# A change to a kernel

A Trainium2 kernel in raw Bass. Each change is traced through the code before it is run; then its result is given, and at the end why.

## The inputs

From the reference program:

~~~python
kernel_name = 'mk_gnn_preln_d4_gnn_r16_d17c29'
~~~

The reference program's inputs, by name, type and shape:

~~~text
x: float32 [6250, 256]
src: int32 [106250]
dst: int32 [106250]
edge_type_8: int32 [106250]
L0_gnn_Wq: float32 [256, 256]
L0_gnn_bq: float32 [256]
L0_gnn_Wk: float32 [256, 256]
L0_gnn_bk: float32 [256]
L0_gnn_Wv: float32 [256, 256]
L0_gnn_bv: float32 [256]
L1_gnn_W_in: float32 [256, 256]
L1_gnn_b_in: float32 [256]
L1_gnn_W_out: float32 [256, 256]
L1_gnn_b_out: float32 [256]
L1_gnn_W_ih: float32 [768, 512]
L1_gnn_b_ih: float32 [768]
L1_gnn_W_hh: float32 [768, 256]
L1_gnn_b_hh: float32 [768]
L2_gnn_weight: float32 [8, 256, 256]
L2_gnn_sl_w: float32 [256, 256]
L2_gnn_sl_b: float32 [256]
L3_gnn_W: float32 [256, 256]
L3_gnn_att_src: float32 [8, 32]
L3_gnn_att_dst: float32 [8, 32]
L3_gnn_bias: float32 [256]
L3_gnn_gamma: float32 [256]
L3_gnn_beta: float32 [256]
~~~

## The kernel

This version passes the check below. Parts that the changes do not touch are left out, as marked.

~~~python
from contextlib import ExitStack
import numpy as np
import concourse.bass as bass
from concourse import mybir
F32, I32, U8, BF16 = mybir.dt.float32, mybir.dt.int32, mybir.dt.uint8, mybir.dt.bfloat16
ALU, ACT, AX = mybir.AluOpType, mybir.ActivationFunctionType, mybir.AxisListType
DVE = mybir.EngineType.DVE
PE = mybir.EngineType.PE
P = 128
N, D, HEADS, DH, RELS, EDGES = 6250, 256, 8, 32, 8, 106250
TILES = 50
NP = TILES * P
COLS = 16 * -(-EDGES // (16 * P))
SLOTS = 880
GROUP = 8
RING = 16
ITERS = SLOTS // RING
# ... lines 18 to 20 left out
BIG = 1e38
# ... lines 22 to 25 left out
assert P * COLS + (TILES - 1) * (P - 1) < (SLOTS + 1) * P and SLOTS % RING == 0
class Chain:
# ... lines 28 to 39 left out
    def step(self, ins):
        ins.then_inc(self.sem, 1)
        self.n += 1
        return self.n
    def wait(self, n=None):
        self.eng.wait_ge(self.sem, self.base + (self.n if n is None else n))
    def then(self, ins):
        self.step(ins)
        self.wait()
# ... lines 49 to 51 left out
def build(nc, ctx, a, out):
# ... lines 53 to 58 left out
    def tile_rows(table, t, width=None):
        return table[bass.ds(t * P, P), :] if width is None else table[bass.ds(t * P, P), 0:width]
# ... lines 61 to 71 left out
    rows = sb("rows", [P, RING, ROW])
    oh = sb("oh", [P, 2, GROUP, P])
# ... lines 74 to 86 left out
    last = sb("last", [P, SLOTS])
# ... lines 88 to 96 left out
    idx = sb("idx", [P, RING], I32)
    idx2 = sb("idx2", [P, RING], I32)
    rdeg = sb("rdeg", [P, TILES])
    small = sb("small", [P, 64])
    psum = ctx.enter_context(nc.psum_tensor("psum", [P, 8, 512], F32))
    stage = sem("stage")
    ring = [sem(f"ring{b}") for b in range(RING)]
# ... lines 104 to 110 left out
    def prev(i, p, n=2):
        return n * i + p + 1
# ... lines 113 to 118 left out
    KEYS, EROWS = 1024, P * COLS // 1024
# ... lines 120 to 128 left out
    MASKS = 4
    mask = [kh[0:EROWS, 8 * KEYS + k * KEYS // 2:8 * KEYS + (k + 1) * KEYS // 2].bitcast(BF16) for k in range(MASKS)]
    PROWS = P - EROWS
# ... lines 132 to 157 left out
    def const_sync(sp):
        for to, name in ((u_dst, "dst"), (u_src, "src"), (u_typ, "typ")):
            sp.dma_start(to, a[name].rearrange("p c -> (p c)").rearrange("(r k) -> r k", k=KEYS)).then_inc(loaded, 16)
# ... lines 161 to 163 left out
    def const_gpsimd(pool):
        g = nc.gpsimd
        for b in range(RING):
            pool.dma_start(oh[:, 0, b, 0:8] if b < GROUP else oh[:, 1, b - GROUP, 0:8],
# ... lines 168 to 191 left out
        for b in range(RING):
# ... lines 193 to 197 left out
    def merge(c, to, of, d, flip=False, hi=None):
        v = nc.vector
        lo, hi = blocks(of, d)[:, :, 0], blocks(of, d)[:, :, 1] if hi is None else hi
        to_lo, to_hi = blocks(to, d)[:, :, 0], blocks(to, d)[:, :, 1]
        c.step(v.tensor_tensor(to_lo, lo, hi[:, :, ::-1] if flip else hi, ALU.min))
        c.then(v.tensor_tensor(to_hi, hi, lo[:, :, ::-1] if flip else lo, ALU.max))
# ... lines 204 to 207 left out
    def const_vector(dve):
# ... lines 209 to 240 left out
        c.then(v.tensor_tensor(idle, iota_row[0:PROWS, :].unsqueeze(1).to_broadcast([PROWS, PBLK, P]),
                               pad_f.unsqueeze(2).to_broadcast([PROWS, PBLK, P]), ALU.is_ge))
        c.step(v.tensor_scalar(idle_i, idle, 63.0, None, ALU.mult))
        c.then(v.tensor_copy(pads, tile1_pad_i.unsqueeze(2).to_broadcast([PROWS, PBLK, P])))
# ... lines 245 to 254 left out
        for k in range(FIRST_K + 1, LAST_K + 1):
# ... lines 256 to 260 left out
            merge(c, keys[1 - at], ps_cols(0), 1 << m, hi=upper(0, 1 << m))
# ... lines 262 to 267 left out
            merge(c, keys[1 - at], ps_cols(1), KEYS // 2, hi=upper(1, KEYS // 2))
# ... lines 269 to 273 left out
    def const_scalar(act):
        for m in range(PHASES):
            for half, d in enumerate((1 << m, KEYS // 2)):
                act.wait_ge(cols_turned, 2 * m + half + 1)
                nc.scalar.copy(upper(half, d), blocks(ps_cols(half), d)[:, :, 1]).then_inc(upper_kept, 1)
    SORTED = (sum(range(1, FIRST_K + 1)) + sum(range(FIRST_K + 1, LAST_K + 1)) + PHASES) % 2
    def const_tensor(pe):
        t = nc.tensor
        pe.wait_ge(consts, 11)
        for n in range(TILES - 1):
            pe.wait_ge(mask_ready, n + 1)
            for b in range(PBLK):
                mm = t.matmul(psum[:, 4, n:n + 1], mask[n % MASKS][:, b * P:(b + 1) * P], one_b[0:EROWS],
                              start=b == 0, stop=b == PBLK - 1)
            mm.then_inc(mask_used, 1)
        pe.wait_ge(cnt_ready, 1)
        by_row = tcount.rearrange("p (r b) -> p r b", b=PBLK)
        for b in range(PBLK):
            mm = t.matmul(psum[0:PROWS, 5, b:b + 1], by_row[:, :, b], ones[:, 0:1], start=True, stop=True)
        mm.then_inc(pads_ps, 1)
        at = sum(range(1, FIRST_K + 1)) % 2
        for m in range(PHASES):
            for half, stages in enumerate((1, m + 1)):
                at = (at + stages) % 2
                pe.wait_ge(cols_ready, 2 * m + half + 1)
                for b in range(PBLK):
                    mm = t.transpose(ps_cols(half)[:, b * P:(b + 1) * P], keys[at][:, b * P:(b + 1) * P], ident[:, :])
                mm.then_inc(cols_turned, 1)
# ... lines 302 to 326 left out
    def reload_vector(dve):
# ... lines 328 to 348 left out
        c.then(v.tensor_copy(last[:, :].rearrange("p (g s) -> p g s", s=GROUP), by_slot(6)))
    def reload_tensor(pe):
        def turn_blocks(bank, of):
            for s in range(GROUP):
                mm = nc.tensor.transpose(psum[:, bank + s // 4, (s % 4) * P:(s % 4 + 1) * P], of(s), ident[:, :])
            return mm
# ... lines 355 to 379 left out
    def tile_loop(eng, lo, step, count=None):
        def both(i, final=False):
# ... lines 382 to 390 left out
    def stream(sp, lo, table, outputs, used):
        def load(i, p):
            sp.wait_ge(used, prev(i, p))
            sp.dma_start(xb[p], tile_rows(table, 2 * (i - lo) + p)).then_inc(x_in[p], 16)
        def step(i, p, more):
            if more:
                load(i + 1, p)
            outputs(i, p)
# ... lines 399 to 418 left out
    def turn(pe, i, p):
        pe.wait_ge(norm_ready, now(i, p))
        for k in range(2):
            mm = nc.tensor.transpose(psum[:, p, k * P:(k + 1) * P], nb[p][:, k * P:(k + 1) * P], ident[:, :])
        mm.then_inc(turn_ps, 1)
# ... lines 424 to 426 left out
    def project(to, p, w, width, at, size, bias=None):
        for k in range(2):
            mm = nc.tensor.matmul(to, ht[p][:, k * P:(k + 1) * P], w[:, k * width + at:k * width + at + size],
                                  start=k == 0, stop=bias is None and k == 1)
        if bias is not None:
            mm = nc.tensor.matmul(to, ones[0:1, :], bias, start=False, stop=True)
        return mm
    def load_weights(sp, *pairs):
        for to, of in pairs:
            sp.dma_start(to, of).then_inc(weights_sem, 16)
# ... lines 437 to 451 left out
    def l0_vector(dve):
# ... lines 453 to 459 left out
        def step(i, p, ni, np_):
            if ni is not None:
                prepare(ni, np_)
            dve.wait_ge(proj_ps, now(i, p))
            nc.vector.tensor_copy(kh3[:, bass.ds(2 * i + p, 1), 0:D].rearrange("p a f -> p (a f)"),
                                  psum[:, 4 + p, 0:D]).then_inc(dve_evac, 1)
        prepare(0, 0)
        tile_loop(dve, 0, step, 2 * 3)
    def l0_scalar(act):
# ... lines 469 to 471 left out
        def step(i, p, ni, np_):
            if ni is not None:
                prepare(ni, np_)
            act.wait_ge(qv_ps, now(i, p))
            act.wait_ge(out_a[p], 16 * (i + 1))
            nc.scalar.mul(qv[p][:, 0:D], psum[:, 2 + p, 0:D], scale_q)
            nc.scalar.copy(qv[p][:, D:], psum[:, 2 + p, D:2 * D]).then_inc(a_ready, 1)
        prepare(0, 0)
        tile_loop(act, 0, step)
    def l0_tensor(pe):
        def step(i, p, ni, np_):
            pe.wait_ge(ht_ready, now(i, p))
            pe.wait_ge(a_ready, prev(i, p))
            project(psum[:, 2 + p, :], p, wts, W0, 0, 2 * D, brow[:, 0:2 * D]).then_inc(qv_ps, 1)
            if ni is not None:
                turn(pe, ni, np_)
            pe.wait_ge(dve_evac, prev(i, p))
            project(psum[:, 4 + p, 0:D], p, wts, W0, 2 * D, D, brow[:, 2 * D:3 * D]).then_inc(proj_ps, 1)
# ... lines 490 to 497 left out
    oh_ready, agg_done, acc_done = sem("oh_ready"), sem("agg_done"), sem("acc_done")
    def fetch_indices(pool, j, s0, h, table_idx):
        pool.wait_ge(ring[h * GROUP + GROUP - 1], landed(j - 1))
        nc.gpsimd.tensor_copy(idx[:, h * GROUP:(h + 1) * GROUP],
                              table_idx[:, bass.ds(s0 + h * GROUP, GROUP)]).then_inc(idx_ready, 1)
        pool.wait_ge(idx_ready, 2 * j + h + 1)
    def gather(pool, j, b, table, width):
        pool.wait_ge(agg_done, prev(j, b, RING))
        waited(pool)
        nc.gpsimd.indirect_dma_start(rows[:, b, 0:width], None, table,
                                     bass.IndirectOffsetOnAxis(idx[:, b:b + 1], 0)).then_inc(ring[b], 16)
    def slot_tiles(engine, s0, count=RING):
        _, tiles = nc.values_load_multi_w_load_instructions(
            tile_i[0:1, bass.ds(s0, count)], engines=[engine], min_val=0, max_val=TILES - 1,
# ... lines 512 to 518 stand in the diff
            ALU.is_equal).then_inc(oh_ready, 1)
    def aggregate(pe, j, b, at, width, banks=(6, 7)):
        pe.wait_ge(acc_done, now(j, b - len(banks), RING))
        nc.tensor.matmul(psum[:, banks[b % len(banks)], 0:width], oh[:, b // GROUP, b % GROUP],
                         rows[:, b, at:at + width], start=True, stop=True).then_inc(agg_done, 1)
    def accumulate(dve, j, b, tile, width, banks=(6, 7)):
        dve.wait_ge(agg_done, now(j, b, RING))
        dve.wait_ge(acc_done, now(j, b - 1, RING))
        to = acc3[:, bass.ds(tile, 1), 0:width].rearrange("p a f -> p (a f)")
        nc.vector.tensor_tensor(to, to, psum[:, banks[b % len(banks)], 0:width], ALU.add).then_inc(acc_done, 1)
    oht_ps, oht_sb, oht16_sb, wide_ready = sem("oht_ps"), sem("oht_sb"), sem("oht16_sb"), sem("wide_ready")
    key_ps, pair_used = sem("key_ps"), sem("pair_used")
    score_ready, score_ps, seg_ready = sem("score_ready"), sem("score_ps"), sem("seg_ready")
    scan_ready, back_ps, best_ready = sem("scan_ready"), sem("back_ps"), sem("best_ready")
    best_ps, max_ready, max_ps = sem("best_ps"), sem("max_ready"), sem("max_ps")
# ... lines 534 to 536 left out
    def att_place(*shape, part=P, count=2):
        size = int(np.prod(shape))
        at = att_at[0]
        att_at[0] += count * size
        assert att_at[0] <= wts.shape[1]
        return [wts[0:part, at + k * size:at + (k + 1) * size] for k in range(count)]
    att_at = [0]
    GH = GROUP * HEADS
    score = att_place(GH)
    shift = att_place(GH)
    BESTW, TOPW = GROUP * (HEADS + 1), 9 * HEADS
    best3 = att_place(3 * BESTW)
    best = [b[:, 0:BESTW] for b in best3]
    seg = att_place(P, part=GH)
    run = att_place(P, part=GH)
    pen = att_place(GROUP)
    mark = att_place(9 * HEADS + 1)
    found, ahead = att_place(9 * HEADS), att_place(9 * HEADS)
    both3 = att_place(3 * 2 * TOPW)
    top, halves = [b[:, 0:TOPW] for b in both3], [b[:, TOPW:2 * TOPW] for b in both3]
    pair2 = att_place(2 * HEADS)
    edge_half, edge_sum = att_place(2 * GH), att_place(2 * GH)
    mold = att_place(HEADS)
    alpha = att_place(HEADS)
    def hs(ap):
        return ap.rearrange("p (h s) -> p h s", s=GROUP)
    def sh(ap):
        return ap.rearrange("p (s h) -> p s h", h=HEADS)
    def one_hot_place():
        at = att_at[0]
        att_at[0] += GROUP * P
        assert att_at[0] <= wts.shape[1]
        return wts[:, at:at + GROUP * P].bitcast(BF16).rearrange("p (h g e) -> p h g e", h=2, g=GROUP)
    oh16, oht16 = one_hot_place(), one_hot_place()
# ... lines 571 to 580 stand in the diff
            step = c.then if k == 0 else (lambda ins: ins)
            last_one = step(v.tensor_tensor(rest, x, upper_half(x), ALU.subtract))
        return last_one
    def h9(ap):
# ... lines 585 to 595 stand in the diff
        hi = lo + ITERS - 1
        banks = (1, 5, 6, 7)
        def steps(step, j, final=False):
            step(j, 0, j, 1)
            step(j, 1, None if final else j + 1, 0)
        def slot(j, h):
            return (j - lo) * RING + h * GROUP
        def on_gpsimd(pool):
            for j in range(lo, lo + ITERS):
                for h in range(2):
                    fetch_indices(pool, j, (j - lo) * RING, h, src_i)
                    for b in range(h * GROUP, (h + 1) * GROUP):
                        gather(pool, j, b, table, width)
        def turn_hot(pe, j, h):
            i = j - shift_j
            pe.wait_ge(oh_ready, 2 * j + h + 1)
            pe.wait_ge(oht16_sb, now(i, h - 1))
            for b in range(GROUP):
                mm = nc.tensor.transpose(ps_turn[:, b * P:(b + 1) * P], oh16[:, h, b], ident16)
            mm.then_inc(oht_ps, 1)
        def keys_of(pe, j, h, q, tiles):
            i = j - shift_j
            pe.wait_ge(oht_sb, now(i, h))
            pe.wait_ge(pair_used, now(i, 4 * h + q - 2, 8))
            for b in range(2):
                tile = kh3[:, bass.ds(tiles[2 * q + b], 1), 0:D].rearrange("p a f -> p (a f)")
                mm = nc.tensor.matmul(ps_pair(q)[:, b * D:(b + 1) * D], oht[:, h, 2 * q + b], tile,
                                      start=True, stop=True)
            mm.then_inc(key_ps, 1)
        def turn_scores(pe, j, h):
            pe.wait_ge(score_ready, now(j - shift_j, h))
            waited(pe, "pe")
            nc.tensor.transpose(ps_score, score[h], ident[:, :]).then_inc(score_ps, 1)
        def turn_back(pe, j, h):
            pe.wait_ge(scan_ready, now(j - shift_j, h))
            waited(pe, "pe")
            nc.tensor.transpose(ps_back, run[h], ident[0:GH, 0:GH]).then_inc(back_ps, 1)
# ... lines 633 to 641 stand in the diff
            if not dot:
# ... lines 643 to 655 stand in the diff
            for s in slots:
                if s % 2 == 0:
                    pe.wait_ge(msg_ready, now(j - shift_j, 4 * h + s // 2, 8))
                aggregate(pe, j, h * GROUP + s, vat, ACCW, banks)
        def tensor_step(pe, j, h, jn, hn):
# ... lines 661 to 673 stand in the diff
            if more and not dot:
                turn_scores(pe, jn, hn)
            sums_of(pe, j, h, range(2, 4))
            if more and dot:
                keys_of(pe, jn, hn, 3, tiles)
            if more and not dot:
                turn_back(pe, jn, hn)
            sums_of(pe, j, h, range(4, 8))
            if more and dot:
                turn_scores(pe, jn, hn)
                turn_back(pe, jn, hn)
        def on_tensor(pe):
            turn_hot(pe, lo, 0)
            if dot:
# ... lines 688 to 692 left out
            for j in range(lo, hi):
                steps(lambda *a: tensor_step(pe, *a), j)
            steps(lambda *a: tensor_step(pe, *a), hi, True)
        def keep_turned(act, j, h):
            i = j - shift_j
            act.wait_ge(oht_ps, now(i, h))
            act.wait_ge(max_ps, prev(i, h))
            if dot:
                act.wait_ge(key_ps, prev(i, 4 * h + 3, 8))
                nc.scalar.copy(oht[:, h].rearrange("p g e -> p (g e)"), ps_turn).then_inc(oht_sb, 1)
            nc.scalar.copy(oht16[:, h].rearrange("p g e -> p (g e)"), ps_turn).then_inc(oht16_sb, 1)
        def widen(act, j, h):
            act.wait_ge(oh_ready, 2 * j + h + 1)
            act.wait_ge(agg_done, prev(j, h * GROUP + GROUP - 1, RING))
            nc.scalar.copy(oh[:, h].rearrange("p g e -> p (g e)"),
                           oh16[:, h].rearrange("p g e -> p (g e)")).then_inc(wide_ready, 1)
        def marks_of(act, j, h):
# ... lines 710 to 716 stand in the diff
                          -BIG).then_inc(mark_ready, 1)
        def fetch_halves(act, j, h):
            act.wait_ge(shifted, prev(j - shift_j, h))
            tiles = slot_tiles(mybir.EngineType.Activation, slot(j, h), GROUP)
            for s in range(GROUP):
                ins = nc.scalar.copy(
                    both3[h].rearrange("p (k b h s) -> p k b h s", k=3, b=2, s=GROUP + 1)[:, :, 1, :, s + 1],
                    adst_parts[:, :, bass.ds(tiles[s], 1), :].rearrange("p k a f -> p k (a f)"))
            ins.then_inc(halves_set, 1)
        def scalar_step(act, j, h, jn, hn):
            i = j - shift_j
            if not dot:
                tiles = slot_tiles(mybir.EngineType.Activation, slot(j, h), GROUP)
            if jn is not None:
                keep_turned(act, jn, hn)
# ... lines 732 to 734 left out
            nc.scalar.activation(rows[:, h * GROUP:(h + 1) * GROUP, vat + D:vat + ACCW], sh(shift[h]),
                                 ACT.Exp).then_inc(weight_ready, 1)
            if jn is not None:
                widen(act, jn, hn)
                marks_of(act, jn, hn)
                if not dot:
                    fetch_halves(act, jn, hn)
            if not dot:
                for s in range(GROUP):
                    act.wait_ge(kept, (j - lo) * RING + h * GROUP + s + 1)
                    nc.scalar.copy(m3[:, bass.ds(tiles[s], 1), :].rearrange("p a f -> p (a f)"),
                                   h9(top[h])[:, :, s + 1]).then_inc(kept, 1)
        def on_scalar(act):
            if not dot:
# ... lines 749 to 752 left out
            if not dot:
                fetch_halves(act, lo, 0)
            for j in range(lo, hi):
                steps(lambda *a: scalar_step(act, *a), j)
            steps(lambda *a: scalar_step(act, *a), hi, True)
        def group_rows(h):
            return rows[:, h * GROUP:(h + 1) * GROUP, :]
        def multiply_keys(dve, j, h, q):
            for b in range(2):
                dve.wait_ge(ring[h * GROUP + 2 * q + b], landed(j))
            dve.wait_ge(key_ps, now(j - shift_j, 4 * h + q, 8))
# ... lines 764 to 766 left out
        def sum_scores(dve, j, h):
            dve.wait_ge(pair_used, now(j - shift_j, 4 * h + 3, 8))
            nc.vector.tensor_reduce(score[h].rearrange("p (h s) -> p s h", s=GROUP),
                                    group_rows(h)[:, :, 0:D].rearrange("p s (h d) -> p s h d", h=HEADS),
                                    axis=AX.X, op=ALU.add).then_inc(score_ready, 1)
        def source_scores(dve, c, j, h):
            for b in range(GROUP):
                dve.wait_ge(ring[h * GROUP + b], landed(j))
            nc.vector.tensor_copy(score[h].rearrange("p (h s) -> p s h", s=GROUP),
                                  group_rows(h)[:, :, D:ACCW]).then_inc(score_ready, 1)
        def scan_scores(dve, c, j, h):
            i = j - shift_j
# ... lines 779 to 785 stand in the diff
            c.then(nc.vector.tensor_tensor(hs(best[h][:, 0:GH]), hs(ps_back),
                                           lastg.unsqueeze(1).to_broadcast([P, HEADS, GROUP]), ALU.mult))
            parts = [best3[h][:, k * BESTW:(k + 1) * BESTW] for k in range(3)]
            split(c, nc.vector, parts, GH).then_inc(best_ready, 1)
# ... lines 790 to 798 stand in the diff
            c.then(v.tensor_tensor_scan(ahead[h], mark[h][:, 0:9 * HEADS], found[h], -BIG, ALU.add, ALU.max))
            c.then(v.tensor_tensor_scan(top[h][:, ::-1], mark[h][:, 1:9 * HEADS + 1][:, ::-1], ahead[h][:, ::-1],
                                        -BIG, ALU.add, ALU.max))
            split(c, v, [both3[h][:, 2 * k * TOPW:(2 * k + 1) * TOPW] for k in range(3)], TOPW).then_inc(max_ready, 1)
            old, new = h9(found[h])[:, :, 0], h9(top[h])[:, :, 0]
            if not dot:
                dve.wait_ge(halves_set, 2 * (j - lo) + h + 1)
                half = h9(halves[h])[:, :, 1]
                c.step(v.tensor_tensor(pair2[h][:, 0:HEADS], old, half, ALU.add))
                c.then(v.tensor_tensor(pair2[h][:, HEADS:], new, half, ALU.add))
                c.then(v.scalar_tensor_tensor(pair2[h], pair2[h], 0.2, pair2[h], ALU.mult, ALU.max))
                old, new = pair2[h][:, 0:HEADS], pair2[h][:, HEADS:]
            v.tensor_tensor(mold[h], old, new, ALU.subtract).then_inc(fall_ready, 1)
        def shift_scores(dve, c, j, h):
# ... lines 813 to 822 stand in the diff
                                   ALU.add))
            c.then(v.tensor_tensor(sums[:, 1], part[:, :, 0], part[:, :, 1], ALU.add))
            c.then(v.scalar_tensor_tensor(edge_sum[h], edge_sum[h], 0.2, edge_sum[h], ALU.mult, ALU.max))
            v.tensor_tensor(shift[h], edge_sum[h][:, 0:GH], edge_sum[h][:, GH:], ALU.subtract).then_inc(shifted, 1)
        def lower_sums(dve, c, j, h, tile):
            v = nc.vector
            dve.wait_ge(alpha_ready, now(j - shift_j, h))
            acc0 = acc3[:, bass.ds(tile, 1), :].rearrange("p a f -> p (a f)")
            dve.wait_ge(acc_done, now(j, h * GROUP - 1, RING))
            c.step(v.tensor_tensor(acc0[:, 0:D].rearrange("p (h d) -> p h d", h=HEADS),
                                   acc0[:, 0:D].rearrange("p (h d) -> p h d", h=HEADS),
                                   alpha[h].unsqueeze(2).to_broadcast([P, HEADS, DH]), ALU.mult))
            c.step(v.tensor_tensor(acc0[:, D:ACCW], acc0[:, D:ACCW], alpha[h], ALU.mult))
        def weigh_values(dve, j, h, q):
            if q == 0:
                dve.wait_ge(weight_ready, now(j - shift_j, h))
            val = group_rows(h)[:, 2 * q:2 * q + 2, vat:vat + D].rearrange("p s (h d) -> p s h d", h=HEADS)
            wgt = group_rows(h)[:, 2 * q:2 * q + 2, vat + D:vat + ACCW]
            nc.vector.tensor_tensor(val, val, wgt.unsqueeze(3).to_broadcast([P, 2, HEADS, DH]),
                                    ALU.mult).then_inc(msg_ready, 1)
        def vector_step(dve, c, j, h, jn, hn, first=False):
            more = jn is not None
            back = 0 if first else 4
            tiles = slot_tiles(DVE, slot(j, h) - back, GROUP + back)
            def add_before(slots):
                for s in slots:
                    b = h * GROUP - 4 + s
# ... lines 850 to 858 stand in the diff
            shift_scores(dve, c, j, h)
            lower_sums(dve, c, j, h, tiles[back])
            weigh_values(dve, j, h, 0)
            if more and not dot:
                source_scores(dve, c, jn, hn)
            for q in range(1, 4):
                weigh_values(dve, j, h, q)
            c.wait()
            if dot:
                for s in range(4):
                    if more:
                        multiply_keys(dve, jn, hn, s)
# ... lines 871 to 876 stand in the diff
                add(1)
                if more:
# ... lines 879 to 884 stand in the diff
        def on_vector(dve):
            v, c = nc.vector, v_own.bind(dve)
            if dot:
                dve.wait_ge(sums_clear, 1)
            else:
                c.step(v.memset(acc[:, :], 0.0))
            for h in range(2):
                c.step(v.memset(h9(mark[h][:, 0:9 * HEADS])[:, :, 0], -BIG))
                c.step(v.memset(mark[h][:, 9 * HEADS:], -BIG))
                c.step(v.memset(best3[h][:, BESTW:], 0.0))
# ... lines 895 to 900 stand in the diff
                sum_scores(dve, lo, 0)
            else:
                source_scores(dve, c, lo, 0)
            scan_scores(dve, c, lo, 0)
            vector_step(dve, c, lo, 0, lo, 1, first=True)
            vector_step(dve, c, lo, 1, lo + 1, 0)
            for j in range(lo + 1, hi):
                steps(lambda *a: vector_step(dve, c, *a), j)
            steps(lambda *a: vector_step(dve, c, *a), hi, True)
            dve.wait_ge(acc_done, now(hi, RING - 1, RING))
# ... lines 911 to 914 left out
    def l0e_sync(sp):
        def outputs(i, p):
# ... lines 917 to 920 left out
            sp.dma_start(tile_rows(h1_tab, t),
                         kh3[:, bass.ds(t, 1), 0:D].rearrange("p a f -> p (a f)")).then_inc(out_b[p], 16)
# ... lines 923 to 926 left out
    def l0e_vector(dve):
        v, c = nc.vector, v_own.bind(dve)
        def prepare(i, p):
            total = acc3[:, bass.ds(2 * (i - TI) + p, 1), :].rearrange("p a f -> p (a f)")
# ... lines 931 to 933 left out
            c.then(v.tensor_tensor(x1b[p].rearrange("p (h d) -> p h d", h=HEADS),
                                   total[:, 0:D].rearrange("p (h d) -> p h d", h=HEADS),
                                   zinv[p].unsqueeze(2).to_broadcast([P, HEADS, DH]), ALU.mult))
# ... lines 937 to 940 left out
        def step(i, p, ni, np_):
            if ni is not None:
                prepare(ni, np_)
            normalise(dve, c, i, p, x1b)
            dve.wait_ge(norm_ready, now(i, p))
            v.tensor_scalar_max(kh3[:, bass.ds(2 * (i - TI) + p, 1), 0:D].rearrange("p a f -> p (a f)"), nb[p],
                                0.0).then_inc(b_ready, 1)
# ... lines 948 to 950 left out
    def l0e_scalar(act):
        root(act, TI, 0)
        tile_loop(act, TI, lambda i, p, ni, np_: ni is not None and root(act, ni, np_))
# ... lines 954 to 964 left out
    USES = RING // TABLES
    same = oht
    K1 = ITERS
    def l1_gpsimd(pool):
        pool.wait_ge(ones_set, 1)
        with pool.Fori(K1, K1 + ITERS) as j:
            i = j - K1
            for h in range(2):
                fetch_indices(pool, j, i * RING, h, src_i)
                for b in range(h * GROUP, (h + 1) * GROUP):
                    gather(pool, j, b, h1_tab, D)
                for b in range(h * GROUP, (h + 1) * GROUP):
                    k, n = b % TABLES, b // TABLES
                    pool.wait_ge(out_sb, now(i, b, RING))
# ... lines 979 to 981 left out
                    nc.gpsimd.indirect_dma_start(
                        src_sum[k], bass.IndirectOffsetOnAxis(idx2[:, b:b + 1], 0),
# ... lines 984 to 986 left out
    def l1_vector(dve):
# ... lines 988 to 992 left out
        with dve.Fori(K1, K1 + ITERS) as j:
            i = j - K1
            c.enter(i, 2 * (GROUP + 2))
            s0 = i * RING
            tiles = slot_tiles(DVE, s0)
            for h in range(2):
                one_hots(dve, j, s0, h)
                for q in range(2):
                    dve.wait_ge(out_ps, prev(i, h * GROUP + 4 * q + 3, RING))
                v.tensor_copy(srcb[h], src_f[:, bass.ds(s0 + h * GROUP, GROUP)]).then_inc(srcb_ready, 1)
                dve.wait_ge(srcb_ready, now(i, h))
                for q in range(2):
                    dve.wait_ge(row_ps, now(i, 2 * h + q, 4))
                    v.tensor_tensor(same[:, h, 4 * q:4 * q + 4], psum[:, q, :].rearrange("p (g e) -> p g e", g=4),
                                    srcb[h][:, 4 * q:4 * q + 4].unsqueeze(2).to_broadcast([P, 4, P]),
# ... lines 1008 to 1022 left out
        dve.wait_ge(acc_done, now(K1 + ITERS - 1, RING - 1, RING))
    def l1_scalar(act):
        act.wait_ge(ones_set, 1)
        with act.Fori(K1, K1 + ITERS) as j:
            i = j - K1
            for h in range(2):
                for q in range(2):
                    act.wait_ge(merged_ps, now(i, 2 * h + q, 4))
                    nc.scalar.copy(merged[:, h, 4 * q:4 * q + 4].rearrange("p g e -> p (g e)"),
                                   psum[:, 2 + q, :]).then_inc(merged_sb, 1)
                for b in range(h * GROUP, (h + 1) * GROUP):
                    act.wait_ge(out_ps, now(i, b, RING))
                    act.wait_ge(table_done[b % TABLES], ZEROED + 16 * ((i - 1) * USES + b // TABLES + 1))
                    nc.scalar.copy(rows[:, b, OUT_AT:OUT_AT + KHW], psum[:, 4 + b % 2, 0:KHW]).then_inc(out_sb, 1)
    def l1_tensor(pe):
        t = nc.tensor
        pe.wait_ge(ones_set, 1)
        with pe.Fori(K1, K1 + ITERS) as j:
            i = j - K1
            tiles = slot_tiles(PE, i * RING)
            for h in range(2):
                pe.wait_ge(srcb_ready, now(i, h))
                for q in range(2):
                    pe.wait_ge(same_ready, now(i, 2 * h + q - 2, 4))
                    for b in range(4):
                        mm = t.matmul(psum[:, q, b * P:(b + 1) * P],
                                      srcb[h][:, 4 * q + b:4 * q + b + 1].to_broadcast([P, P]), ident[:, :],
                                      start=True, stop=True)
                    mm.then_inc(row_ps, 1)
                pe.wait_ge(oh_ready, 2 * j + h + 1)
                for q in range(2):
                    pe.wait_ge(same_ready, now(i, 2 * h + q, 4))
                    pe.wait_ge(merged_sb, now(i, 2 * h + q - 2, 4))
                    for b in range(4):
                        mm = t.matmul(psum[:, 2 + q, b * P:(b + 1) * P], oh[:, h, 4 * q + b],
                                      same[:, h, 4 * q + b], start=True, stop=True)
                    mm.then_inc(merged_ps, 1)
                for b in range(GROUP):
# ... lines 1061 to 1063 left out
                    pe.wait_ge(out_sb, now(i, n - 2, RING))
                    tile = kh3[:, bass.ds(tiles[n], 1), :].rearrange("p a f -> p (a f)")
# ... lines 1066 to 1076 left out
    oh_flat, place[0] = oh[:, :, :, :].rearrange("p h g e -> p (h g e)"), 0
# ... lines 1078 to 1088 left out
    def gru_sync(sp):
# ... lines 1090 to 1094 left out
        def load_sums(i, p):
            sp.wait_ge(pre_ready, prev(i, p))
# ... lines 1097 to 1116 left out
    def gru_vector(dve):
        v, c = nc.vector, v_own.bind(dve)
        def prepare(i, p):
            t = 2 * i + p
            total = acc3[:, bass.ds(t, 1), :].rearrange("p a f -> p (a f)")
# ... lines 1122 to 1131 left out
            c.step(v.tensor_copy(rdeg[:, bass.ds(t, 1)], cinv[p][:, 0:1]))
            v.tensor_scalar(gin[p], total[:, 0:D], cinv[p][:, 0:1], None, ALU.mult)
            v.tensor_scalar(gout[p], part[0][:, 0:D], cinv[p][:, 1:2], None, ALU.mult)
            v.tensor_copy(gh[p], kh3[:, bass.ds(t, 1), 0:D].rearrange("p a f -> p (a f)")).then_inc(pre_ready, 1)
        def step(i, p, ni, np_):
            if ni is not None:
                prepare(ni, np_)
            dve.wait_ge(pre_ready, now(i, p))
            dve.wait_ge(gx_in[p], 16 * (i + 1))
            c.step(v.tensor_tensor(gx[p], gx[p], gh[p], ALU.add))
            dve.wait_ge(gate_sb, now(i, p))
            dve.wait_ge(cand_ps, now(i, p))
            c.then(v.tensor_tensor(gate[p][:, 0:D], gate[p][:, 0:D], psum[:, 5 + 2 * p, D:2 * D], ALU.mult))
            v.tensor_tensor(gate[p][:, 0:D], gate[p][:, 0:D], psum[:, 5 + 2 * p, 0:D], ALU.add).then_inc(new_ready, 1)
            dve.wait_ge(cand_ready, now(i, p))
            c.then(v.tensor_tensor(cand[p], cand[p], gh[p], ALU.subtract))
            c.then(v.tensor_tensor(cand[p], cand[p], gate[p][:, D:2 * D], ALU.mult))
            c.then(v.tensor_tensor(gx[p], gx[p], cand[p], ALU.add))
            dve.sem_inc(x2_ready, 1)
# ... lines 1151 to 1155 left out
    def gru_scalar(act):
        s = nc.scalar
        def turned(i, p):
            act.wait_ge(gt_ps, now(i, p))
            s.copy(gt[p], psum[:, 0, :])
            s.copy(ght[p], psum[:, 1, 0:D])
            s.copy(gind[p], psum[0:1, 1, D:2 * D]).then_inc(gt_sb, 1)
        def convolved(i, p):
            act.wait_ge(conv_ps, now(i, p))
            s.copy(gct[p], psum[:, 2 + p, :]).then_inc(conv_sb, 1)
        def step(i, p, ni, np_):
            act.wait_ge(gate_ps, now(i, p))
            s.activation(gate[p], psum[:, 4 + 2 * p, :], ACT.Sigmoid).then_inc(gate_sb, 1)
            if ni is not None:
                turned(ni, np_)
                convolved(ni, np_)
            act.wait_ge(new_ready, now(i, p))
            s.activation(cand[p], gate[p][:, 0:D], ACT.Tanh).then_inc(cand_ready, 1)
# ... lines 1174 to 1176 left out
    def gru_tensor(pe):
        t = nc.tensor
        def turn_all(i, p):
# ... lines 1180 to 1186 left out
            for w in range(2):
                mm = t.matmul(psum[0:1, 1, D + w * P:D + (w + 1) * P], cone[p][:, w:w + 1], ident[:, :],
                              start=True, stop=True)
            mm.then_inc(gt_ps, 1)
        def convolve(i, p):
            pe.wait_ge(gt_sb, now(i, p))
            pe.wait_ge(conv_sb, prev(i, p))
            for w, (wc, bc) in enumerate(((w_in, b_in), (w_out, b_out))):
                for o in range(2):
                    to = psum[:, 2 + p, (2 * w + o) * P:(2 * w + o + 1) * P]
                    for k in range(2):
                        t.matmul(to, wc[:, k * D + o * P:k * D + (o + 1) * P],
                                 gt[p][:, (2 * w + k) * P:(2 * w + k + 1) * P], start=k == 0, stop=False)
                    mm = t.matmul(to, bc[:, o * P:(o + 1) * P], gind[p][:, w * P:(w + 1) * P],
                                  start=False, stop=True)
            mm.then_inc(conv_ps, 1)
        def gates(i, p):
            bank = psum[:, 4 + 2 * p, :]
            pe.wait_ge(conv_sb, now(i, p))
            pe.wait_ge(gate_sb, prev(i, p))
# ... lines 1207 to 1213 left out
        def candidate_in(i, p):
            bank = psum[:, 5 + 2 * p, :]
            pe.wait_ge(new_ready, prev(i, p))
# ... lines 1217 to 1227 left out
        def step(i, p, ni, np_):
            gates(i, p)
            if ni is not None:
                turn_all(ni, np_)
            candidate_in(i, p)
            if ni is not None:
                convolve(ni, np_)
            candidate_hidden(i, p)
# ... lines 1236 to 1250 left out
    def rel_sync(sp):
        load_weights(sp, (wts[:, 0:2 * W2].rearrange("p (k n) -> p k n", k=2), kmajor(a["w2"], 2)),
                     (brow[:, 0:D], a["b2"]))
        def outputs(i, p):
# ... lines 1255 to 1258 left out
            sp.dma_start(hw_tab[bass.ds((2 * li + p) * P * RELS, P * RELS), :].rearrange("(n r) f -> n (r f)", r=RELS),
# ... lines 1260 to 1266 left out
    def rel_vector(dve):
# ... lines 1268 to 1274 left out
        def step(i, p, ni, np_):
            li = i - 2 * TI
            if ni is not None:
                prepare(ni, np_)
            dve.wait_ge(chunk_ps, now(li, 5 * p + 3, 10))
            dve.wait_ge(out_a[p], 16 * (i + 1))
            v.tensor_copy(hwb[p][:, 1536:2048], psum[:, 5, :]).then_inc(chunk_dve, 1)
            dve.wait_ge(chunk_dve, now(li, 2 * p, 4))
            dve.sem_inc(a_ready, 1)
            dve.wait_ge(chunk_ps, now(li, 5 * p + 4, 10))
            v.tensor_tensor(xsb[p], psum[:, 6, 0:D], xsb[p], ALU.add).then_inc(chunk_dve, 1)
            dve.wait_ge(chunk_dve, now(li, 2 * p + 1, 4))
            dve.sem_inc(b_ready, 1)
        prepare(2 * TI, 0)
        tile_loop(dve, 2 * TI, step, 2 * 4)
    def rel_scalar(act):
# ... lines 1291 to 1293 left out
        def step(i, p, ni, np_):
            li = i - 2 * TI
            act.wait_ge(out_a[p], 16 * (i + 1))
            for k, (at, size) in enumerate(CHUNKS[:ON_ACT]):
                act.wait_ge(chunk_ps, now(li, 5 * p + k, 10))
                nc.scalar.copy(hwb[p][:, at:at + size], psum[:, 2 + k, :]).then_inc(chunk_act, 1)
                if k == 1 and ni is not None:
                    prepare(ni, np_)
        prepare(2 * TI, 0)
        tile_loop(act, 2 * TI, step)
    def rel_tensor(pe):
        def step(i, p, ni, np_):
            li = i - 2 * TI
            pe.wait_ge(ht_ready, now(i - TI, p))
            for k, (at, size) in enumerate(CHUNKS):
                if k == 3 and ni is not None:
                    turn(pe, ni, np_)
                if k < ON_ACT:
                    pe.wait_ge(chunk_act, now(li, 3 * (p - 1) + k, 6))
                else:
                    pe.wait_ge(chunk_dve, now(li, 2 * (p - 1) + k - ON_ACT, 4))
                project(psum[:, 2 + k, 0:size], p, wts, W2, at, size,
                        brow[:, 0:D] if k == 4 else None).then_inc(chunk_ps, 1)
# ... lines 1317 to 1321 left out
    def l2_gpsimd(pool):
        with pool.Fori(K2, K2 + ITERS) as j:
            for h in range(2):
                fetch_indices(pool, j, (j - K2) * RING, h, rel_i)
                for b in range(h * GROUP, (h + 1) * GROUP):
                    gather(pool, j, b, hw_tab, D)
    def l2_vector(dve):
        dve.wait_ge(sums_clear, 2)
        with dve.Fori(K2, K2 + ITERS) as j:
            s0 = (j - K2) * RING
            tiles = slot_tiles(DVE, s0)
            for h in range(2):
                one_hots(dve, j, s0, h)
                for b in range(h * GROUP, (h + 1) * GROUP):
                    accumulate(dve, j, b, tiles[b], D)
        dve.wait_ge(acc_done, now(K2 + ITERS - 1, RING - 1, RING))
# ... lines 1338 to 1363 left out
    def l3_vector(dve):
        v, c = nc.vector, v_own.bind(dve)
        def prepare(i, p):
# ... lines 1367 to 1369 left out
            v.scalar_tensor_tensor(x3b[p], acc3[:, bass.ds(t, 1), 0:D].rearrange("p a f -> p (a f)"),
                                   rdeg[:, bass.ds(t, 1)], xb[p], ALU.mult, ALU.add).then_inc(x_used, 1)
# ... lines 1372 to 1376 left out
        def step(i, p, ni, np_):
            t = 2 * (i - 3 * TI) + p
            if ni is not None:
                prepare(ni, np_)
            dve.wait_ge(act_evac, now(i - 3 * TI, p))
            c.step(v.tensor_tensor(prod[p][:, 0:D], xr[p][:, 0:D], att_src, ALU.mult))
            n = c.step(v.tensor_tensor(prod[p][:, D:], xr[p][:, 0:D], att_dst, ALU.mult))
            c.wait(n - 1)
            c.step(v.tensor_reduce(xr[p][:, D:ACCW], prod[p][:, 0:D].rearrange("p (h d) -> p h d", h=HEADS),
                                   axis=AX.X, op=ALU.add))
            tgt = adst3[:, bass.ds(t, 1), :].rearrange("p a f -> p (a f)")
            c.wait(n)
            c.then(v.tensor_reduce(tgt, prod[p][:, D:].rearrange("p (h d) -> p h d", h=HEADS),
                                   axis=AX.X, op=ALU.add))
            c.then(v.tensor_tensor(aself[p], xr[p][:, D:ACCW], tgt, ALU.add))
            c.then(v.scalar_tensor_tensor(own3[:, bass.ds(t, 1), :].rearrange("p a f -> p (a f)"),
                                          aself[p], 0.2, aself[p], ALU.mult, ALU.max))
            dve.sem_inc(b_ready, 1)
        dve.wait_ge(att_in, 16)
        c.then(v.memset(mnode[:, :], -BIG))
# ... lines 1397 to 1400 left out
    def l3_scalar(act):
# ... lines 1402 to 1404 left out
        def step(i, p, ni, np_):
            act.wait_ge(proj_ps, now(i - 2 * TI, p))
            act.wait_ge(out_a[p], 16 * (i + 1))
            nc.scalar.copy(xr[p][:, 0:D], psum[:, 2 + p, 0:D]).then_inc(act_evac, 1)
            if ni is not None:
                prepare(ni, np_)
        prepare(3 * TI, 0)
        tile_loop(act, 3 * TI, step)
    def l3_tensor(pe):
        def step(i, p, ni, np_):
            pe.wait_ge(ht_ready, now(i - TI, p))
            pe.wait_ge(act_evac, prev(i - 3 * TI, p))
            project(psum[:, 2 + p, 0:D], p, wts, D, 0, D).then_inc(proj_ps, 1)
            if ni is not None:
                turn(pe, ni, np_)
# ... lines 1420 to 1439 left out
    def final_vector(dve):
# ... lines 1441 to 1454 left out
        def total_of(t, n):
            return acc3[0:n, bass.ds(t, 1), 0:D].rearrange("p a f -> p (a f)")
        def finish(tiles, i):
            for t, n, p in tiles:
                def factor(f):
                    return t8(f)[0:n, bass.ds(t, 1), :].rearrange("p a f -> p (a f)").unsqueeze(2) \
# ... lines 1461 to 1518 left out
    def final_tensor(pe):
        def rows_of(t, n, start=False, stop=False):
            pe.wait_ge(row_ready, t + 1)
            row = acc3[0:n, bass.ds(t, 1), 0:D].rearrange("p a f -> p (a f)")
            return nc.tensor.matmul(psum[:, 0, 0:D], ones[0:n, :], row, start=start, stop=stop)
        def squares_of(t, n, p, start=False, stop=False):
            pe.wait_ge(sq_ready, t + 1)
            mm = nc.tensor.matmul(psum[:, 1, 0:D], ones[0:n, :], sq[p][0:n], start=start, stop=stop)
            return mm.then_inc(var_ps if stop else sq_used, 1)
        pe.sem_inc(sq_used, 2)
        rows_of(0, P, start=True)
# ... lines 1530 to 1534 left out
        squares_of(0, P, 0, start=True)
# ... lines 1536 to 1576 left out
    def start_vector(dve):
# ... lines 1578 to 1581 left out
        give(dve, RING, acc_done)
# ... lines 1583 to 1652 left out
~~~

## The check

Each version is built for the chip and then run in the instruction-level simulator with its race detector on. The run must end, and the outputs must be finite and agree with the reference within bounds. A version can fail by a data race, a semaphore race, a deadlock, NaN or inf, wrong values, a read of memory that it has not written, or a refusal by the build. The simulator fills memory that was never written with NaN and refuses most reads of bytes that still belong to an earlier tile. The race detector takes semaphore waits and drains, with what follows from them, as order. Queue order serves between TensorE's matmuls and transposes, except in the row-tile case below; on another engine it does not order a compute instruction's write after an earlier compute instruction's read, whatever the distance. It also counts as data races, when nothing orders them, two engines on one PSUM bank and 32-partition quadrant, reads included; two matmuls from different row tiles of one tiling mode into one bank and quadrant; and two Pool instructions in which different Q7 cores both read or both write the same 16 partitions, the cores being counted from each operand's start partition. A wait on an engine's compute instruction covers its earlier compute instructions. Most reads of SBUF or PSUM bytes last written under another tensor's name are refused, padding included.

## Change 1, to the kernel above

~~~diff
--- before.py
+++ after.py
@@ -512,7 +512,8 @@
             skip_runtime_bounds_check_because="a minimum with TILES - 1 made them")
         return tiles
     def one_hots(dve, j, s0, h, to=oh):
-        dve.wait_ge(agg_done, prev(j, h * GROUP + GROUP - 1, RING))
+        if to is oh:
+            dve.wait_ge(agg_done, prev(j, h * GROUP + GROUP - 1, RING))
         nc.vector.tensor_tensor(
             to[:, h], iota_row[:, :].unsqueeze(1).to_broadcast([P, GROUP, P]),
             dl[:, bass.ds(s0 + h * GROUP, GROUP)].unsqueeze(2).to_broadcast([P, GROUP, P]),
@@ -571,10 +572,10 @@
     ident16 = att_place(P // 2, count=1)[0].bitcast(BF16)
     def upper_half(ap):
         return ap.bitcast(BF16).rearrange("p (n t) -> p n t", t=2)[:, :, 1]
-    def best_part(h, k):
-        return upper_half(best3[h][:, k * BESTW:(k + 1) * BESTW]).rearrange("p (c s) -> p c s", s=GROUP)
-    def both_part(h, k):
-        return upper_half(both3[h][:, 2 * k * TOPW:2 * (k + 1) * TOPW]).rearrange("p (k h s) -> p k h s", k=2, s=GROUP + 1)
+    def best_parts(h):
+        return upper_half(best3[h]).rearrange("p (k c s) -> p k c s", k=3, s=GROUP)
+    def both_parts(h):
+        return upper_half(both3[h]).rearrange("p (k b h s) -> p k b h s", k=3, b=2, s=GROUP + 1)
     def split(c, v, parts, width):
         for k in range(2):
             x, rest = parts[k][:, 0:width], parts[k + 1][:, 0:width]
@@ -585,11 +586,13 @@
         return ap.rearrange("p (h s) -> p h s", s=GROUP + 1)
     ps_turn = psum[:, 0, :].bitcast(BF16)
     ps_pair = lambda q: psum[:, 2 + q % 2, :]
-    ps_score = psum[0:GH, 4, 0:P]
-    ps_back = psum[:, 4, P:P + GH]
-    ps_best = psum[:, 4, 256:256 + GROUP * 9].rearrange("p (s c) -> p s c", c=9)
-    ps_max = psum[:, 4, 384:384 + GH]
-    ps_both = psum[:, 4, 384:384 + 2 * GH].rearrange("p (s k h) -> p s k h", k=2, h=HEADS)
+    ps_score = psum[0:GH, 5, 384:384 + P]
+    ps_back = psum[:, 6, 384:384 + GH]
+    ps_best = psum[:, 4, 0:3 * BESTW].rearrange("p (s k c) -> p s k c", k=3, c=9)
+    ps_max = psum[:, 4, 256:256 + 3 * GH].rearrange("p (s k h) -> p s k h", k=3, h=HEADS)
+    ps_both = psum[:, 2, 0:6 * GH].rearrange("p (s k b h) -> p s k b h", k=3, b=2, h=HEADS)
+    placed = att_place(BESTW)
+    peak = att_place(GH)
     def attention(k, ka, dot, table, width, vat):
         lo = k * ITERS
         shift_j = lo - ka * ITERS
@@ -633,9 +636,7 @@
         def best_of(pe, j, h):
             pe.wait_ge(best_ready, now(j - shift_j, h))
             for s in range(GROUP):
-                for k in range(3):
-                    mm = nc.tensor.matmul(ps_best[:, s, :], oh16[:, h, s], best_part(h, k)[:, :, s],
-                                          start=k == 0, stop=k == 2)
+                mm = nc.tensor.matmul(ps_best[:, s], oh16[:, h, s], best_parts(h)[:, :, :, s], start=True, stop=True)
             mm.then_inc(best_ps, 1)
         def maxima_of(pe, j, h):
             pe.wait_ge(oht16_sb, now(j - shift_j, h))
@@ -643,13 +644,12 @@
                 pe.wait_ge(halves_set, 2 * (j - lo) + h + 1)
             pe.wait_ge(max_ready, now(j - shift_j, h))
             for s in range(GROUP):
-                for k in range(3):
-                    if dot:
-                        mm = nc.tensor.matmul(sh(ps_max)[:, s, :], oht16[:, h, s], both_part(h, k)[:, 0, :, s + 1],
-                                              start=k == 0, stop=k == 2)
-                    else:
-                        mm = nc.tensor.matmul(ps_both[:, s], oht16[:, h, s], both_part(h, k)[:, :, :, s + 1],
-                                              start=k == 0, stop=k == 2)
+                if dot:
+                    mm = nc.tensor.matmul(ps_max[:, s], oht16[:, h, s], both_parts(h)[:, :, 0, :, s + 1],
+                                          start=True, stop=True)
+                else:
+                    mm = nc.tensor.matmul(ps_both[:, s], oht16[:, h, s], both_parts(h)[:, :, :, :, s + 1],
+                                          start=True, stop=True)
             mm.then_inc(max_ps, 1)
         def sums_of(pe, j, h, slots):
             pe.wait_ge(wide_ready, 2 * (j - shift_j) + h + 1)
@@ -661,13 +661,13 @@
             more = jn is not None
             if more and dot:
                 tiles = slot_tiles(PE, slot(jn, hn), GROUP)
-            best_of(pe, j, h)
             if more:
                 turn_hot(pe, jn, hn)
-            maxima_of(pe, j, h)
+            best_of(pe, j, h)
             if more and dot:
                 keys_of(pe, jn, hn, 0, tiles)
                 keys_of(pe, jn, hn, 1, tiles)
+            maxima_of(pe, j, h)
             sums_of(pe, j, h, range(0, 2))
             if more and dot:
                 keys_of(pe, jn, hn, 2, tiles)
@@ -710,7 +710,9 @@
             i = j - shift_j
             act.wait_ge(scan_ready, prev(i, h))
             nc.scalar.mul(seg[h], starts[:, bass.ds(2 * (j - lo) + h, 1), :].rearrange("p a e -> p (a e)"),
-                          -BIG).then_inc(seg_ready, 1)
+                          -BIG)
+            act.wait_ge(best_ps, prev(i, h))
+            nc.scalar.copy(best[h][:, GH:], last[:, bass.ds(slot(j, h), GROUP)]).then_inc(seg_ready, 1)
             act.wait_ge(max_ready, prev(i, h))
             nc.scalar.mul(h9(mark[h][:, 0:9 * HEADS])[:, :, 1:9],
                           new_tile[:, bass.ds(slot(j, h), GROUP)].unsqueeze(1).to_broadcast([P, HEADS, GROUP]),
@@ -779,7 +781,6 @@
             dve.wait_ge(score_ps, now(i, h))
             dve.wait_ge(seg_ready, now(i, h))
             nc.vector.tensor_tensor_scan(run[h], seg[h], ps_score, -BIG, ALU.add, ALU.max).then_inc(scan_ready, 1)
-            c.step(nc.vector.tensor_copy(best[h][:, GH:], last[:, bass.ds(slot(j, h), GROUP)]))
         def take_best(dve, c, j, h):
             dve.wait_ge(back_ps, now(j - shift_j, h))
             lastg = last[:, bass.ds(slot(j, h), GROUP)]
@@ -790,9 +791,11 @@
         def update_maxima(dve, c, j, h):
             v, i = nc.vector, j - shift_j
             dve.wait_ge(best_ps, now(i, h))
-            c.then(v.tensor_scalar(pen[h].unsqueeze(2), ps_best[:, :, HEADS:HEADS + 1], -1.0, BIG,
+            at_node = placed[h].rearrange("p (s c) -> p s c", c=9)
+            c.then(v.tensor_reduce(at_node, ps_best.rearrange("p s k c -> p s c k"), axis=AX.X, op=ALU.add))
+            c.then(v.tensor_scalar(pen[h].unsqueeze(2), at_node[:, :, HEADS:HEADS + 1], -1.0, BIG,
                                    ALU.add, ALU.mult))
-            c.step(v.tensor_tensor(h9(found[h])[:, :, 1:9].rearrange("p h s -> p s h"), ps_best[:, :, 0:HEADS],
+            c.step(v.tensor_tensor(h9(found[h])[:, :, 1:9].rearrange("p h s -> p s h"), at_node[:, :, 0:HEADS],
                                    pen[h].unsqueeze(2).to_broadcast([P, GROUP, HEADS]), ALU.add))
             c.then(v.tensor_copy(h9(found[h])[:, :, 0], h9(top[1 - h])[:, :, 8]))
             dve.wait_ge(mark_ready, now(i, h))
@@ -813,10 +816,12 @@
             v, i = nc.vector, j - shift_j
             dve.wait_ge(max_ps, now(i, h))
             if dot:
-                v.tensor_tensor(sh(shift[h]), score[h].rearrange("p (h s) -> p s h", s=GROUP), sh(ps_max),
+                c.then(v.tensor_reduce(sh(peak[h]), ps_max.rearrange("p s k h -> p s h k"), axis=AX.X, op=ALU.add))
+                v.tensor_tensor(sh(shift[h]), score[h].rearrange("p (h s) -> p s h", s=GROUP), sh(peak[h]),
                                 ALU.subtract).then_inc(shifted, 1)
                 return
-            c.then(v.tensor_copy(edge_half[h], ps_both.rearrange("p s k h -> p (s k h)")))
+            c.then(v.tensor_reduce(edge_half[h].rearrange("p (s b h) -> p s b h", b=2, h=HEADS),
+                                   ps_both.rearrange("p s k b h -> p s b h k"), axis=AX.X, op=ALU.add))
             part = edge_half[h].rearrange("p (s k h) -> p s k h", k=2, h=HEADS)
             sums = edge_sum[h].rearrange("p (k s h) -> p k s h", k=2, h=HEADS)
             c.step(v.tensor_tensor(sums[:, 0], score[h].rearrange("p (h s) -> p s h", s=GROUP), part[:, :, 1],
@@ -850,9 +855,11 @@
                     accumulate(dve, j if b >= 0 else j - 1, b % RING, tiles[s], ACCW, banks)
             def add(s):
                 accumulate(dve, j, h * GROUP + s, tiles[back + s], ACCW, banks)
+            def hots_after_next():
+                if jn is not None and (jn, hn) != (hi, 1):
+                    dve.wait_ge(wide_ready, 2 * (j - shift_j) + h + 1)
+                    one_hots(dve, jn + hn, slot(jn + hn, 0), h, oh16)
             take_best(dve, c, j, h)
-            if more:
-                one_hots(dve, jn, slot(jn, 0), hn, oh16)
             add_before(range(0, back // 2))
             update_maxima(dve, c, j, h)
             add_before(range(back // 2, back))
@@ -871,6 +878,7 @@
                     add(s)
                 if more:
                     sum_scores(dve, jn, hn)
+                    hots_after_next()
                     scan_scores(dve, c, jn, hn)
             else:
                 add(0)
@@ -879,6 +887,7 @@
                     scan_scores(dve, c, jn, hn)
                 add(2)
                 add(3)
+                hots_after_next()
             if not more:
                 for s in range(4, 8):
                     accumulate(dve, j, h * GROUP + s, tiles[back + s], ACCW, banks)
@@ -895,6 +904,7 @@
             c.step(v.memset(top[1], -BIG))
             c.then(v.tensor_copy(ident16, ident[:, :]))
             one_hots(dve, lo, 0, 0, oh16)
+            one_hots(dve, lo, 0, 1, oh16)
             if dot:
                 for q in range(4):
                     multiply_keys(dve, lo, 0, q)
~~~

### Trace

**Step 1. Hunks in order.**
- `one_hots`: the `agg_done` wait now applies only when `to is oh`.
- `best_parts`, `both_parts`: three-part views over `best3` (3*72 words) and `both3` (432 words).
- PSUM: `ps_score` moves to bank 5, columns 384:512, partitions 0:64. `ps_back` moves to bank 6, columns 384:448. `ps_best` is bank 4, 0:216; `ps_max` is bank 4, 256:448; `ps_both` is bank 2, 0:384. `placed` and `peak` are new.
- `best_of`, `maxima_of`: one matmul per slot instead of three accumulated ones.
- `tensor_step`: `turn_hot`, `best_of`, keys 0 and 1, then `maxima_of`.
- `marks_of`: ScalarE now copies `last` into `best[h][:, GH:]` after a `best_ps` wait; the copy in `scan_scores` goes.
- `update_maxima`, `shift_scores`: a `tensor_reduce` sums the three parts.
- `vector_step`: `hots_after_next` builds one-hots two halves ahead; the prologue makes both halves.

**Step 2. One-hots and the removed wait.** Readers of `oh16[:, h]` are `turn_hot`, `best_of` and `widen`. Before rewriting it, step (j, h) passes `best_ps` in `update_maxima`, which covers `best_of` and the earlier `turn_hot` on PE. It also passes `wide_ready, 2 * (j - shift_j) + h + 1`, which covers `widen`.
Counts: the prologue makes (lo,0) and (lo,1). Step (lo,0) has jn=lo, hn=1, so it writes (lo+1,0). Step (lo,1) has jn=lo+1, hn=0, so it writes (lo+1,1). Step (hi-1,1) writes (hi,1), step (hi,0) is skipped by `(jn, hn) != (hi, 1)`, and step (hi,1) has no jn. The total is 2*ITERS increments in the order that `2 * j + h + 1` expects.

**Step 3. Could the new PE order deadlock?** `turn_hot(jn, hn)` needs a one-hot made a step earlier, so moving it ahead of `best_of` is harmless. Keys 0 and 1 need `oht_sb` from `keep_turned(jn, hn)`. That waits for this `turn_hot`, for `max_ps` of the same half one iteration back, and for older `key_ps`. None needs the current `maxima_of`. Keys 2 need `pair_used` of key 0, which DVE gives after `shift_scores`; `maxima_of` still stands before keys 2. No cycle appears.

**Step 4. Shapes and the moved copy.** `best_parts(h)[:, :, :, s]` is [P,3,9], matching `ps_best[:, s]`. `both_parts` sliced at s+1 is [P,3,2,8] or [P,3,8], matching `ps_both[:, s]` and `ps_max[:, s]`. All lie inside one 2 KiB bank, and each matmul has `start=True` and `stop=True`, so no accumulation group is left open to lose its bits. The reduces take one PSUM input each, which VectorE may read.
The `last` copy on ScalarE waits for `best_ps` of its previous use. Its consumer `best_of` follows `best_ready`, which follows the scan that waited for `seg_ready`. That path is ordered. The size of `wts` is left out, so the 272 added words cannot be summed against it.

**Step 5. Banks 2 and 4.** In bank 4, `maxima_of` in the dot pass waits for `max_ready`, issued after DVE finished with `ps_best`. The next `best_of` waits for `best_ready`, after `shift_scores` read `ps_max`. Bank 2 carries `ps_both` only when `not dot`, when no `keys_of` runs. These are ordered.

**Step 6. Banks 5 and 6, dot pass.** Here `banks = (1, 5, 6, 7)`, so slots 1 and 5 use bank 5, and slots 2 and 6 use bank 6. Does the score transpose meet `accumulate`?
In the dot pass `turn_scores` stands after `sums_of(range(4, 8))`. `score_ready` comes from `sum_scores`, which DVE issues after add(0) to add(3), so the reads of slot 1 are covered. The read of slot 5 is in the next step's `add_before`, after `scan_scores` waited for `score_ps`. For bank 6, `scan_ready` comes after add(2), and slot 6 is read after `take_best` waited for `back_ps`. The next aggregate into bank 5 waits for add(5), which follows the scan. The dot pass holds.

**Step 7. Banks 5 and 6, the pass with `not dot`.** The PE order is `sums_of(0, 2)`, `turn_scores`, `sums_of(2, 4)`, `turn_back`, `sums_of(4, 8)`. The DVE order is `weigh_values` 0, `source_scores` (which gives `score_ready`), `weigh_values` 1 to 3, add(0), add(1), `scan_scores`, add(2), add(3).
Take step (lo,0), with next half (lo,1). PE aggregates slot 0 into bank 1 and slot 1 into bank 5, needing only `msg_ready` of q=0. It then reaches `pe.wait_ge(score_ready, now(j - shift_j, h))`, which `source_scores` satisfies before DVE has even done `weigh_values` 1. The transpose writes partitions 0:64 of bank 5.
DVE's add(1) reads `psum[:, 5, 0:264]` on all partitions and waits for `agg_done` of slot 1, the instruction before the transpose. That wait does not cover the transpose. The transpose's own wait does not cover add(1), which is issued later on DVE.

**Step 8. Does anything else order the pair?** `score_ps` is awaited only in `scan_scores`, after add(1). `waited(pe, "pe")` has its body left out, but it is passed neither a step nor a slot, so the printed call names no `acc_done` count. The columns differ (0:264 against 384:512), yet the Trainium skill's PSUM page says a different address in the same bank and quadrant still collides.

**Step 9. Bank 6 likewise.** `turn_back` waits for `scan_ready`; the next DVE instruction using PSUM is add(2), reading bank 6 with only `agg_done` of slot 2 awaited. PE then writes `psum[:, 6, 384:448]`. `back_ps` is awaited only in the next step's `take_best`. This pair is unordered too, and would be close in time. Formerly both transposes went to bank 4, away from the aggregate banks.

**Step 10. Weighing.** One-hot timing, PE order, shapes and the dot pass close. In the pass without `dot`, PE's transposes into banks 5 and 6 have no order against DVE's add(1) and add(2). That is missing on every schedule, so the race detector is expected to report a PSUM bank conflict; nothing earlier was found to fail.

Verdict before the run: it fails with a data race (chance of passing: 6 in 100).

### Result

The version failed with a data race.

~~~text
PsumBankConflict: PSUM bank conflict (core 0): DVE READ(psum) and the earlier PE WRITE(psum) both use PSUM bank 5, partitions 0-31, and nothing orders them: the earlier instruction is PE instruction #12585 and engine DVE is only synchronized with PE instructions through #12584.
Prior Instruction I-89308 :  PE Matmult out=[dt.float32@psum_set+2944:[[4096, 64], [1, 128]]] in=[dt.float32@ident_set:[[128, 128], [1, 128]], dt.float32@wts_set+64:[[5632, 128], [1, 64]]] start_tensor_calc=True stop_tensor_calc=True is_transpose=True tile_size=(128, 64) tile_position=(0, 0)  update:S[score_ps]++1
Current Instruction I-31081 : DVE TensorTensor out=[dt.float32@acc_set:R[DVE_tmp_31086][[13200, 128], [1, 264]]] in=[dt.float32@acc_set:R[DVE_tmp_31086][[13200, 128], [1, 264]], dt.float32@psum_set+2560:[[4096, 128], [1, 264]]] op=AluOpType.add  update:S[acc_done]++1
~~~

## Why change 1 failed

Another version passed the same check. Against the failing version:

~~~diff
--- before.py
+++ after.py
@@ -586,10 +586,10 @@
         return ap.rearrange("p (h s) -> p h s", s=GROUP + 1)
     ps_turn = psum[:, 0, :].bitcast(BF16)
     ps_pair = lambda q: psum[:, 2 + q % 2, :]
-    ps_score = psum[0:GH, 5, 384:384 + P]
-    ps_back = psum[:, 6, 384:384 + GH]
-    ps_best = psum[:, 4, 0:3 * BESTW].rearrange("p (s k c) -> p s k c", k=3, c=9)
-    ps_max = psum[:, 4, 256:256 + 3 * GH].rearrange("p (s k h) -> p s k h", k=3, h=HEADS)
+    ps_score = psum[0:GH, 4, 0:P]
+    ps_back = psum[:, 4, P:P + GH]
+    ps_best = psum[:, 4, 192:192 + 3 * BESTW].rearrange("p (s k c) -> p s k c", k=3, c=9)
+    ps_max = psum[:, 4, 0:3 * GH].rearrange("p (s k h) -> p s k h", k=3, h=HEADS)
     ps_both = psum[:, 2, 0:6 * GH].rearrange("p (s k b h) -> p s k b h", k=3, b=2, h=HEADS)
     placed = att_place(BESTW)
     peak = att_place(GH)
~~~

In the pass without `dot`, PE runs `sums_of(pe, j, h, range(0, 2))` and then `turn_scores`. With `banks = (1, 5, 6, 7)`, slot 1 is aggregated into bank 5. The change put `ps_score = psum[0:GH, 5, 384:384 + P]` there too.

`source_scores` raises `score_ready` before DVE reaches `add(1)`, so the transpose may write while `add(1)` reads. `add(1)` waits on `agg_done` for slot 1, which is PE's instruction just before the transpose. This matches "synchronized with PE instructions through #12584" against #12585. The offsets agree: 2944 − 2560 = 384, and `wts_set+64` is `score[1]`. `score_ps` is awaited only later, in `scan_scores`.

In the passing kernel bank 4 held the scores, and `accumulate` never reads bank 4. The repair's lines `ps_score = psum[0:GH, 4, 0:P]` and `ps_back = psum[:, 4, P:P + GH]` restore that. This is a cure: `score_ready`, `scan_ready`, `best_ready` and `max_ready` follow DVE's earlier reads of bank 4, so the overlap of `ps_max` with `ps_score` is ordered.

The deciding rule, in the message and the Trainium skill's PSUM page, is by bank and quadrant, whatever the columns. That page says an overlap raises `PSUM_COLLISION` and mostly returns wrong data, so a chip is at risk too (not run).

The trace in hindsight. Steps 7 and 8 decided it: the transpose follows slot 1's aggregate directly, and `score_ps` is awaited too late.

Step 7 is false in "needing only `msg_ready` of q=0": `sums_of` also waits on `wide_ready`, and `aggregate` on `acc_done`. Neither covers `add(1)`. Step 9's "with only `agg_done` of slot 2 awaited" likewise leaves out `accumulate`'s wait on `acc_done` of slot 1, which DVE itself raises and which does not cover `turn_back`.

Step 9's second pair, in bank 6, is real by the code though no run reports it; the passing version lacks it, with `ps_back` in bank 4. A further pair was missed: without `dot`, slot 6's aggregate follows `turn_back` into bank 6 while the next `take_best` may still read `ps_back` (not run).

Step 8 rested on the left-out body of `waited`; the result settles that it did not order the pair. Step 4's open sum for `wts` is settled by the run: the build accepted it.

To carry over. When a PSUM tile moves into the free columns of a bank that other matmuls rotate through, check every engine's access to that whole bank and quadrant, and check that the reader's wait covers the newly placed write, not just the matmul before it, or that the write itself waits for an increment that follows the read.
